# A change to a kernel

A Trainium2 kernel in raw Bass. Each change is traced through the code before it is run; then its result is given, and at the end why.

## The inputs

From the reference program:

~~~python
kernel_name = 'mk_sandwich_d1_jaxref_r4_ce00f2'
~~~

The reference program's inputs, by name, type and shape:

~~~text
L0_attn_x: float32 [8, 1024, 256]
L0_attn_norm_w: float32 [256]
L0_attn_in_proj_w: float32 [3080, 256]
L0_attn_conv_w: float32 [2560, 4]
L0_attn_conv_b: float32 [2560]
L0_attn_dt_bias: float32 [8]
L0_attn_A_log: float32 [8]
L0_attn_D_skip: float32 [8]
L0_attn_gnorm_w: float32 [512]
L0_attn_out_proj_w: float32 [256, 512]
L0_ffn_W_up: float32 [1024, 256]
L0_ffn_W_down: float32 [256, 1024]
L0_ffn_W_q: float32 [512, 256]
L0_ffn_keys: float32 [4, 64, 2, 64]
L0_ffn_down_embed: float32 [1024, 256]
L0_ffn_up_embed: float32 [1024, 256]
~~~

## The kernel

This version passes the check below. Parts that the changes do not touch are left out, as marked.

~~~python
from contextlib import ExitStack
import concourse.bass as bass
from concourse import mybir
P = 128
ALU = mybir.AluOpType
ACT = mybir.ActivationFunctionType
BF16 = mybir.dt.bfloat16
F32 = mybir.dt.float32
U32 = mybir.dt.uint32
AX_X = mybir.AxisListType.X
D = 256
DK = D // P
HEADS = 8
HD = 64
G = 128
INNER = HEADS * HD
XBC = INNER + 2 * HEADS * G
PROJ = INNER + XBC + HEADS
TAPS = 4
CHUNK = 128
CH = 2
# ... lines 22 to 24 left out
XP, BP = INNER // TOK, HEADS // 2
# ... lines 26 to 39 left out
    def __init__(self, sem, per=1):
        self.sem, self.per = sem, per
    def at(self, group, k=0):
        return group * self.per + k + 1
def later(group):
    return not (isinstance(group, int) and group == 0)
# ... lines 46 to 48 left out
    def one(self):
        self.n += 1
        return 1
    def restart(self):
        self.n = 0
def sandwich(nc, x, in_wT, norm_w, conv_w, conv_b, dt_bias, A_log, D_skip, gnorm_w, out_wT,
# ... lines 55 to 59 left out
    with ExitStack() as ctx:
        def sb(name, shape, dt=F32):
            return ctx.enter_context(nc.sbuf_tensor(name, shape, dt))
        def sem(name):
            return ctx.enter_context(nc.semaphore(name))
        def sig(name, per=1):
            return Sig(sem(name), per)
# ... lines 67 to 77 left out
        head_c = sb("head_c", [P, 3, HEADS])
        neg_a = sb("neg_a", [P, HEADS])
        tri = sb("tri", [P, P])
        ones = sb("ones", [P, P])
        ident = sb("ident", [P, P])
        ident_b = sb("ident_b", [P, P], BF16)
        zero_b = sb("zero_b", [P, P], BF16)
        mask_b = sb("mask_b", [P, 4, P], BF16)
        keep_tab = sb("keep_tab", [P, 2, NG])
        half_neg = sb("half_neg", [P, 2 * CH])
        x_in = sb("x_in", [P, CH, D])
        x_res = sb("x_res", [P, CH, D])
        u = sb("u", [P, CH, D])
        hn = sb("hn", [P, CH, D])
        hT = sb("hT", [P, DK, TOK])
        halo_sum = sb("halo_sum", [P, TILES, TAPS - 1])
        halo_part = sb("halo_part", [P, TILES, TAPS - 2])
        acc = sb("acc", [P, 2, 2, TOK])
        halo = sb("halo", [P, TILES, TAPS - 1])
        xbcT = sb("xbcT", [P, TILES, TOK])
        keep = sb("keep", [P, 2])
        dtp = sb("dtp", [P, CH, HEADS])
        dt0 = sb("dt0", [P, CH, HEADS])
        dt1 = sb("dt1", [P, CH, HEADS])
        dt2 = sb("dt2", [P, CH, HEADS])
        dte = sb("dte", [P, CH, HEADS])
        dte2 = sb("dte2", [P, CH, HEADS])
# ... lines 105 to 111 stand in the diff
        lnst = sb("lnst", [P, CH, 6])
        mv1 = sb("mv1", [P, CH, 2])
        mv2 = sb("mv2", [P, CH, 2])
        mv3 = sb("mv3", [P, CH, 2])
        rs12 = sb("rs12", [P, 2 * CH])
        shift12 = sb("shift12", [P, 2 * CH])
        neg_mean = sb("neg_mean", [P, CH])
        neg_mean4 = sb("neg_mean4", [P, CH])
        shift4 = sb("shift4", [P, CH])
        ve = sb("ve", [P, 2 * CH])
        ve3 = sb("ve3", [P, CH])
        ve4 = sb("ve4", [P, CH])
        vey = sb("vey", [P, CH])
        sumst = sb("sumst", [P, CH, 6])
        resst = sb("resst", [P, CH, 6])
        rsy = sb("rsy", [P, CH])
        rs3 = sb("rs3", [P, CH])
        rs4 = sb("rs4", [P, CH])
        Xt = sb("Xt", [P, INNER])
        Xdt = sb("Xdt", [P, INNER])
        Xw = sb("Xw", [P, INNER])
        DX = sb("DX", [P, INNER])
        Btok = sb("Btok", [P, HEADS, G])
        Ldec = sb("Ldec", [P, HEADS, CHUNK])
        sL = sb("sL", [P, HEADS, CHUNK])
# ... lines 137 to 162 left out
        Em = sb("Em", [P, CH * RH, XD, KEYS])
        W = sb("W", [P, EXPERTS])
        WT = sb("WT", [P, ET, P])
        f = sb("f", [P, CH, D])
        fst = sb("fst", [P, CH, 6])
        mvf = sb("mvf", [P, CH, 2])
        vf = sb("vf", [P, CH])
        rsf = sb("rsf", [P, CH])
        banks = [ctx.enter_context(nc.psum_tensor(f"bank{i}", [P, 512], F32)) for i in range(6)]
        ring, pairb, yb, f0 = banks[0:2], banks[2:4], banks[4], banks[5]
        fA = ctx.enter_context(nc.psum_tensor("products", [P, EXPERTS], F32))
        loaded_c = sem("loaded_c")
        loaded_in, loaded_out, loaded_w = sem("loaded_in"), sem("loaded_out"), sem("loaded_w")
        consts = sem("consts")
        folded = sem("folded")
        simw_ps, simw_sb = sem("simw_ps"), sem("simw_sb")
        x_loaded, xres_loaded = sem("x_loaded"), sem("xres_loaded")
        x_read = sig("x_read")
        stored = sem("stored")
        own_dve, own_act, own_pool = sem("own_dve"), sem("own_act"), sem("own_pool")
        arrived_dve, arrived_act, arrived_pool = sem("arrived_dve"), sem("arrived_act"), sem("arrived_pool")
# ... lines 184 to 189 stand in the diff
        conv_done, silu_done = sig("conv_done", TILES), sig("silu_done", PAIRS)
        rows_ps, decay_done = sig("rows_ps", 2 * CH), sig("decay_done", 2 * CH)
        X_ps, X_sb, z_ps, z_done = sig("X_ps", CH), sig("X_sb", CH), sig("z_ps", CH), sig("z_done", CH)
        Bt_ps, Bt_sb = sig("Bt_ps", 2 * CH), sig("Bt_sb", 2 * CH)
        sc_ps, sL_done = sig("sc_ps", 2 * CH), sig("sL_done", 2 * CH)
        Yi_ps, Yi_read = sig("Yi_ps", CH), sig("Yi_read", CH)
        Xdt_done, Xw_done, DX_done = sig("Xdt_done", CH), sig("Xw_done", CH), sig("DX_done", CH)
        S_ps, H_scaled, H_done, H_kept = sig("S_ps", CH), sig("H_scaled", CH), sig("H_done", CH), sig("H_kept")
        bounds_done = sig("bounds_done")
        Yn_ps, Yn_read = sig("Yn_ps", CH), sig("Yn_read", CH)
        y_done, sq_done = sig("y_done", CH), sig("sq_done", CH)
        yT_ps, yT_sb = sig("yT_ps", CH), sig("yT_sb", CH)
        rooty, out_ps, out_read = sig("rooty"), sig("out_ps", CH), sig("out_read")
        stats3, root3, stats4, root4 = sig("stats3"), sig("root3"), sig("stats4"), sig("root4")
        h2_done, h2T_ps, h2T_sb, xres_read = sig("h2_done"), sig("h2T_ps"), sig("h2T_sb"), sig("xres_read")
        sim_ps, sim_sb = sig("sim_ps", CH), sig("sim_sb", CH)
        A_ps = sig("A_ps", CH)
        up_ps, up_done = sig("up_ps", FT // 2), sig("up_done", FT // 2)
        earg_done, ee_done, rden_done = sig("earg_done", CH), sig("ee_done"), sig("rden_done")
        E_done, P_done, Zs_done = (sig(n, CH * RH) for n in ("E_done", "P_done", "Zs_done"))
        Z_done = sig("Z_done", CH * RH)
        clz_done, cls_done = sig("clz_done", CH), sig("cls_done", CH)
        W_part, W_done = sig("W_part", CH * (RH - 1)), sig("W_done", CH)
        WT_ps, WT_sb = sig("WT_ps", 2 * CH), sig("WT_sb", 2 * CH)
        out_part, f_ps, f_sb, x1_kept = sig("out_part"), sig("f_ps"), sig("f_sb"), sig("x1_kept")
        down_ps = sig("down_ps", CH)
        statsf, rootf, o_done = sig("statsf"), sig("rootf"), sig("o_done")
        block = ctx.enter_context(nc.Block())
        def bc(ap, axis, n):
            return ap.unsqueeze(axis).to_broadcast([*ap.shape[:axis], n, *ap.shape[axis:]])
        def heads3(ap):
            return ap.rearrange("p (h d) -> p h d", h=HEADS)
        @block.sync
# ... lines 223 to 245 left out
                    sp.dma_start(x_in[:], xv[g + 1]).then_inc(x_loaded, 16)
            def store(e):
                sp.wait_ge(o_done.sem, o_done.at(e))
                sp.dma_start(ov[e], f[:]).then_inc(stored, 16)
            rows_of(0, True)
            rows_of(1, True)
            with sp.Fori(2, NG - 1) as g:
                rows_of(g, True)
                store(g - 2)
            rows_of(NG - 1, False)
            store(NG - 3)
            store(NG - 2)
            store(NG - 1)
            sp.wait_ge(stored, 16 * NG)
        @block.gpsimd
        def _(pool):
            own = Steps()
            nc.gpsimd.memset(tri[:], 1.0).then_inc(own_pool, own.one())
            nc.gpsimd.memset(ones[:], 1.0).then_inc(own_pool, own.one())
            nc.gpsimd.memset(ident[:], 0.0).then_inc(own_pool, own.one())
            nc.gpsimd.memset(mask_b[:], 0.0).then_inc(own_pool, own.one())
# ... lines 267 to 272 stand in the diff
            nc.gpsimd.memset(keep_tab[:, 1], -FLT_MAX).then_inc(own_pool, own.one())
            pool.wait_ge(own_pool, own.n)
            nc.gpsimd.memset(keep_tab[:, :, 0:NG:SEQ], 0.0).then_inc(own_pool, own.one())
            nc.gpsimd.affine_select(out=tri[:], in_=tri[:], compare_op=ALU.is_ge, fill=0.0,
                                   base=0, pattern=[[1, P]], channel_multiplier=-1)\
                .then_inc(own_pool, own.one())
            nc.gpsimd.affine_select(out=mask_b[:], in_=mask_b[:], compare_op=ALU.is_ge, fill=MASKED,
                                   base=0, pattern=[[0, 4], [1, P]], channel_multiplier=-1)\
                .then_inc(own_pool, own.one())
# ... lines 282 to 287 stand in the diff
            pool.sem_clear(own_pool)
            own.restart()
            def mixer_norm(g):
                pool.wait_ge(stats1.sem, stats1.at(g))
                pool.sem_inc(arrived_pool, 1)
                nc.gpsimd.tensor_scalar(ve[:, 0:CH], mv1[:, :, 1], EPS, None, ALU.add).then_inc(own_pool, own.one())
                nc.gpsimd.tensor_scalar(ve[:, CH:], mv1[:, :, 1], 1.0 + EPS, EPS * EPS, ALU.mult, ALU.add)\
                    .then_inc(own_pool, own.one())
                pool.wait_ge(own_pool, own.n)
                if later(g):
                    pool.wait_ge(hn_done.sem, hn_done.at(g - 1))
                    pool.wait_ge(u_done.sem, u_done.at(g - 1))
                nc.gpsimd.tensor_tensor(rs12[:], ve[:], half_neg[:], ALU.pow).then_inc(own_pool, own.one())
                pool.sem_inc(arrived_pool, 1)
                nc.gpsimd.tensor_scalar(neg_mean[:], mv1[:, :, 0], -1.0, None, ALU.mult).then_inc(own_pool, own.one())
                pool.wait_ge(own_pool, own.n)
                nc.gpsimd.tensor_tensor(shift12[:].rearrange("p (n c) -> p n c", n=2),
                                        rs12[:].rearrange("p (n c) -> p n c", n=2), bc(neg_mean[:], 1, 2), ALU.mult)\
                    .then_inc(root1.sem, 1)
            def mixer_halo(g):
                pool.wait_ge(halo_kept.sem, halo_kept.at(g))
                if later(g):
                    pool.wait_ge(conv_done.sem, conv_done.at(g - 1, TILES - 1))
                nc.gpsimd.tensor_tensor(halo_sum[:], halo[:], cw[:, :, 0:1].to_broadcast([P, TILES, TAPS - 1]), ALU.mult)\
                    .then_inc(own_pool, own.one())
                nc.gpsimd.tensor_tensor(halo_part[:], halo[:, :, 1:], cw[:, :, 1:2].to_broadcast([P, TILES, TAPS - 2]),
                                        ALU.mult).then_inc(own_pool, own.one())
                pool.wait_ge(own_pool, own.n)
                nc.gpsimd.tensor_tensor(halo_sum[:, :, 0:2], halo_sum[:, :, 0:2], halo_part[:], ALU.add)\
                    .then_inc(own_pool, own.one())
                pool.wait_ge(own_pool, own.n)
                nc.gpsimd.tensor_tensor(halo_part[:, :, 0:1], halo[:, :, 2:3], cw[:, :, 2:3], ALU.mult)\
                    .then_inc(own_pool, own.one())
                pool.wait_ge(own_pool, own.n)
                nc.gpsimd.tensor_tensor(halo_sum[:, :, 0:1], halo_sum[:, :, 0:1], halo_part[:, :, 0:1], ALU.add)\
                    .then_inc(own_pool, own.one())
                pool.wait_ge(own_pool, own.n)
                nc.gpsimd.tensor_tensor(halo_sum[:], halo_sum[:], bc(cb[:], 2, TAPS - 1), ALU.add)\
                    .then_inc(halo_summed.sem, 1)
            def mixer_dt_abs(g):
                pool.wait_ge(dt_sb.sem, dt_sb.at(g))
                nc.gpsimd.tensor_tensor(dt0[:], dtp[:], bc(head_c[:, 0, :], 1, CH), ALU.add)\
                    .then_inc(own_pool, own.one())
                pool.wait_ge(own_pool, own.n)
                nc.gpsimd.tensor_scalar(dt2[:], dt0[:], 0.0, 2.0, ALU.max, ALU.mult).then_inc(own_pool, own.one())
                pool.wait_ge(own_pool, own.n)
                nc.gpsimd.tensor_tensor(dt1[:], dt2[:], dt0[:], ALU.subtract).then_inc(dt_abs.sem, 1)
            def mixer_dt(g):
                pool.wait_ge(dte_done.sem, dte_done.at(g))
                pool.sem_inc(arrived_pool, 1)
                nc.gpsimd.tensor_scalar(dt1[:], dte[:], 2.0, None, ALU.add).then_inc(own_pool, own.one())
                pool.wait_ge(own_pool, own.n)
                nc.gpsimd.tensor_tensor(dts[:], dt1[:], minus1[:], ALU.pow).then_inc(own_pool, own.one())
                pool.wait_ge(own_pool, own.n)
                nc.gpsimd.tensor_tensor(dt1[:], dts[:], dte[:], ALU.mult).then_inc(own_pool, own.one())
                pool.wait_ge(own_pool, own.n)
                nc.gpsimd.tensor_tensor(dte2[:], dt1[:], dt1[:], ALU.mult).then_inc(own_pool, own.one())
                pool.wait_ge(own_pool, own.n)
                nc.gpsimd.tensor_scalar(dta[:], dte2[:], 2.0 / 17, 2.0 / 15, ALU.mult, ALU.add)\
                    .then_inc(own_pool, own.one())
                for n in (13, 11, 9, 7, 5, 3, 1):
                    pool.wait_ge(own_pool, own.n)
                    nc.gpsimd.tensor_tensor(dta[:], dta[:], dte2[:], ALU.mult).then_inc(own_pool, own.one())
                    pool.wait_ge(own_pool, own.n)
                    nc.gpsimd.tensor_scalar(dta[:], dta[:], 2.0 / n, None, ALU.add).then_inc(own_pool, own.one())
                pool.wait_ge(own_pool, own.n)
                nc.gpsimd.tensor_tensor(dta[:], dta[:], dt1[:], ALU.mult).then_inc(own_pool, own.one())
                nc.gpsimd.tensor_scalar(dt2[:], dt2[:], 0.5, None, ALU.mult).then_inc(own_pool, own.one())
                pool.wait_ge(own_pool, own.n)
                if later(g):
                    pool.wait_ge(Xw_done.sem, Xw_done.at(g - 1, CH - 1))
                nc.gpsimd.tensor_tensor(dts[:], dta[:], dt2[:], ALU.add).then_inc(own_pool, own.one())
# ... lines 360 to 366 stand in the diff
                if later(g):
                    pool.wait_ge(decay_done.sem, decay_done.at(g - 1, 2 * CH - 1))
# ... lines 369 to 374 stand in the diff
                    pool.wait_ge(H_done.sem, H_done.at(g - 1, CH - 1))
                    pool.wait_ge(Yi_ps.sem, Yi_ps.at(g - 1, CH - 1))
                pool.sem_inc(arrived_pool, 1)
                nc.gpsimd.tensor_scalar(H[:], H[:], keep[:, 0:1], keep[:, 1:2], ALU.min, ALU.max)\
                    .then_inc(H_kept.sem, 1)
            def mixer_scale(g, c):
                pool.wait_ge(X_sb.sem, X_sb.at(g, c))
                if c or later(g):
                    pool.wait_ge(Yn_ps.sem, Yn_ps.at(g, c - 1))
                pool.wait_ge(da_done.sem, da_done.at(g))
                nc.gpsimd.tensor_tensor(heads3(Xdt[:]), heads3(Xt[:]), bc(dts[:, c, :], 2, HD), ALU.mult)\
                    .then_inc(Xdt_done.sem, 1)
                pool.wait_ge(Xdt_done.sem, Xdt_done.at(g, c))
                pool.wait_ge(ecum_done.sem, ecum_done.at(g))
                if c or later(g):
                    pool.wait_ge(S_ps.sem, S_ps.at(g, c - 1))
                nc.gpsimd.tensor_tensor(heads3(Xw[:]), heads3(Xdt[:]), bc(ecum[:, 1, c, :], 2, HD), ALU.mult)\
                    .then_inc(Xw_done.sem, 1)
            def mixer_decay(g, c):
                if c == 0:
                    pool.wait_ge(H_kept.sem, H_kept.at(g))
# ... lines 396 to 399 left out
                nc.gpsimd.tensor_tensor(heads3(H[:]), heads3(H[:]), bc(ecum[:, 2, c, :], 2, HD), ALU.mult)\
                    .then_inc(H_scaled.sem, 1)
            def mixer_skip(g, c):
# ... lines 403 to 405 left out
                nc.gpsimd.tensor_tensor(DX[:].rearrange("p (h d) -> p h d", h=HEADS),
                                        Xt[:].rearrange("p (h d) -> p h d", h=HEADS),
                                        bc(head_c[:, 2, :], 2, HD), ALU.mult).then_inc(DX_done.sem, 1)
            def mixer_root_y(g):
                pool.wait_ge(sq_done.sem, sq_done.at(g, CH - 1))
                pool.sem_inc(arrived_pool, 1)
                nc.gpsimd.tensor_scalar(vey[:], ssq[:], 1.0 / INNER, EPS, ALU.mult, ALU.add)\
# ... lines 413 to 415 left out
            def tail_root(t, stats, mv, scratch, dst, done):
                pool.wait_ge(stats.sem, stats.at(t))
                pool.sem_inc(arrived_pool, 1)
                nc.gpsimd.tensor_scalar(scratch[:], mv[:, :, 1], EPS, None, ALU.add).then_inc(own_pool, own.one())
                pool.wait_ge(own_pool, own.n)
                nc.gpsimd.tensor_tensor(dst[:], scratch[:], half_neg[:, 0:CH], ALU.pow).then_inc(done.sem, 1)
            def tail_root4(t):
# ... lines 423 to 425 left out
                pool.sem_inc(arrived_pool, 1)
                nc.gpsimd.tensor_scalar(ve4[:], mv3[:, :, 1], EPS, None, ALU.add).then_inc(own_pool, own.one())
                nc.gpsimd.tensor_scalar(neg_mean4[:], mv3[:, :, 0], -1.0, None, ALU.mult).then_inc(own_pool, own.one())
# ... lines 429 to 431 left out
                nc.gpsimd.tensor_tensor(shift4[:], rs4[:], neg_mean4[:], ALU.mult).then_inc(root4.sem, 1)
            def weigh(e, c, *heads):
                for h in heads:
# ... lines 435 to 441 left out
                    nc.gpsimd.tensor_tensor(Em[:, k], bc(ee[:, k, 0:XD], 2, KEYS),
                                            bc(ee[:, k, XD:XD + KEYS], 1, XD), ALU.mult).then_inc(E_done.sem, 1)
            def collect(e, c, *heads):
                flat = [Em[:, c * RH + h].rearrange("p a b -> p (a b)") for h in range(RH)]
                for h in heads:
# ... lines 447 to 451 left out
                    if h >= 2:
                        pool.wait_ge(W_part.sem, W_part.at(e, c * (RH - 1) + h - 2))
                    nc.gpsimd.tensor_tensor(W[:], flat[0] if h == 1 else W[:], flat[h], ALU.add)\
                        .then_inc(W_part.sem, 1)
                    if h == RH - 1:
                        pool.wait_ge(cls_done.sem, cls_done.at(e, c))
                        pool.wait_ge(W_part.sem, W_part.at(e, c * (RH - 1) + RH - 2))
                        nc.gpsimd.tensor_tensor(W[:, EXPERTS - 1:], W[:, EXPERTS - 1:], clsum[:, c:c + 1], ALU.add)\
                            .then_inc(W_done.sem, 1)
            def do_group(g, e, f, n):
                a, b, c = g is not None, e is not None, f is not None
                if a:
                    mixer_dt_abs(g)
                if b:
                    tail_root4(e)
                if c:
                    collect(f, 0, 2, 3)
                if a:
                    mixer_dt(g)
                    mixer_keep(g)
                if c:
# ... lines 473 to 478 stand in the diff
                if a:
                    mixer_scale(g, 0)
                    mixer_skip(g, 0)
                if b:
                    weigh(e, 0, 0)
                if a:
                    mixer_decay(g, 0)
                if b:
                    weigh(e, 0, 1, 2, 3)
                if c:
                    tail_root(f, statsf, mvf, vf, rsf, rootf)
                if a:
                    mixer_scale(g, 1)
                    mixer_skip(g, 1)
                    mixer_decay(g, 1)
                if b:
                    weigh(e, 1, 0, 1)
                if a:
                    mixer_root_y(g)
                if b:
# ... lines 499 to 516 left out
        @block.scalar
        def _(act):
            own = Steps()
            act.wait_ge(loaded_c, 16 * 9)
            nc.scalar.activation(neg_a[:], head_c[:, 1, :], ACT.Exp).then_inc(own_act, own.one())
            act.wait_ge(own_act, own.n)
            nc.scalar.mul(neg_a[:], neg_a[:], -1.0).then_inc(own_act, own.one())
            for k in range(DK):
                act.wait_ge(simw_ps, k + 1)
                nc.scalar.activation(w_sim[:, k, :], ring[k][:, :], ACT.Copy).then_inc(own_act, own.one())
            act.wait_ge(own_act, own.n)
            act.sem_inc(simw_sb, 1)
# ... lines 529 to 541 left out
            def mixer_u(g):
# ... lines 543 to 550 left out
                act.sem_inc(x_read.sem, 1)
            def mixer_hT(g):
# ... lines 553 to 555 left out
                nc.scalar.activation(hT[:], yb[:].rearrange("p (k t) -> p k t", k=DK), ACT.Copy)\
                    .then_inc(hT_sb.sem, 1)
            def mixer_dt(g):
                act.wait_ge(dt_ps.sem, dt_ps.at(g))
                if later(g):
                    act.wait_ge(da_done.sem, da_done.at(g - 1))
                nc.scalar.activation(dtp[:], yb[:, 0:CH * HEADS].rearrange("p (c h) -> p c h", c=CH), ACT.Copy)\
# ... lines 563 to 566 left out
            def silu(g, j):
                act.wait_ge(conv_done.sem, conv_done.at(g, 2 * j + 1))
                nc.scalar.activation(xbcT[:, 2 * j:2 * j + 2, :], acc[:, j % 2], ACT.Silu)\
                    .then_inc(silu_done.sem, 1)
            def mixer_pair(g, j):
                r = j % 2
                ps = ring[j % 2]
                act.wait_ge(pair_ps.sem, pair_ps.at(g, j))
                if j == 0:
                    act.wait_ge(halo_summed.sem, halo_summed.at(g))
                nc.scalar.activation(halo[:, 2 * j:2 * j + 2, :],
                                     ps[:].rearrange("p (a t) -> p a t", a=2)[:, :, TOK - TAPS + 1:], ACT.Copy)\
                    .then_inc(halo_taken.sem, 1)
                if j >= 2 or later(g):
                    act.wait_ge(silu_done.sem, silu_done.at(g, j - 2))
                for a in range(2):
                    t = 2 * j + a
                    last = nc.scalar.activation(acc[:, r, a], ps[:, a * TOK:(a + 1) * TOK], ACT.Identity,
                                                scale=cw[:, t, TAPS - 1:TAPS], bias=cb[:, t:t + 1])
                last.then_inc(pair_begun.sem, 1)
            def mixer_cum(g):
# ... lines 588 to 596 stand in the diff
                    act.wait_ge(H_done.sem, H_done.at(g - 1, CH - 1))
                nc.scalar.activation(ecum[:], cum[:], ACT.Exp).then_inc(ecum_done.sem, 1)
            def mixer_decay(g, c):
                for q in range(2):
                    act.wait_ge(rows_ps.sem, rows_ps.at(g, 2 * c + q))
                    k = 2 * c + q
                    if k >= 2 or later(g):
                        act.wait_ge(sL_done.sem, sL_done.at(g, k - 2))
                    for i in range(4):
                        h = 4 * q + i
                        last = nc.scalar.activation(Ldec[:, h, :], pairb[q][:, i * P:(i + 1) * P], ACT.Exp,
                                                    bias=ncum[:, c, h:h + 1])
                    last.then_inc(decay_done.sem, 1)
            def mixer_move(g, c):
                act.wait_ge(X_ps.sem, X_ps.at(g, c))
                if c or later(g):
                    act.wait_ge(Xw_done.sem, Xw_done.at(g, c - 1))
                if c or later(g):
                    act.wait_ge(DX_done.sem, DX_done.at(g, c - 1))
                nc.scalar.activation(Xt[:], ring[c][:], ACT.Copy).then_inc(X_sb.sem, 1)
            def mixer_B(g, c):
                for q in range(2):
# ... lines 619 to 621 left out
                    nc.scalar.activation(Btok[:, 4 * q:4 * q + 4, :],
                                         pairb[q][:].rearrange("p (h t) -> p h t", h=4), ACT.Copy)\
# ... lines 624 to 635 left out
            def mixer_yT(g, c):
# ... lines 637 to 639 left out
                nc.scalar.activation(yT[:], pairb[c][:], ACT.Copy).then_inc(yT_sb.sem, 1)
# ... lines 641 to 647 left out
            def tail_keep(t):
# ... lines 649 to 651 left out
                nc.scalar.activation(x1_late[:], x1[:], ACT.Copy).then_inc(x1_kept.sem, 1)
            def tail_h2T(t):
# ... lines 654 to 656 left out
                nc.scalar.activation(h2T[:], yb[:].rearrange("p (k t) -> p k t", k=DK), ACT.Copy)\
                    .then_inc(h2T_sb.sem, 1)
            def ffn_sim(e, c):
# ... lines 660 to 662 left out
                nc.scalar.activation(sim[:, c].rearrange("p a h k -> p (a h k)"), yb[:], ACT.Copy)\
                    .then_inc(sim_sb.sem, 1)
            def ffn_up(e, j):
# ... lines 666 to 668 left out
                nc.scalar.activation(hid[:, 2 * j:2 * j + 2, :], yb[:].rearrange("p (a t) -> p a t", a=2), ACT.Silu)\
# ... lines 670 to 686 left out
            def ffn_WT(e, c):
                for q in range(2):
# ... lines 689 to 693 left out
                    nc.scalar.activation(WT[:, 4 * q:4 * q + 4, :],
                                         pairb[q][:].rearrange("p (h t) -> p h t", h=4), ACT.Copy)\
                        .then_inc(WT_sb.sem, 1)
            def ffn_out(e):
# ... lines 698 to 700 left out
                nc.scalar.activation(f[:], f0[:].rearrange("p (c d) -> p c d", c=CH), ACT.Copy).then_inc(f_sb.sem, 1)
# ... lines 702 to 799 left out
        @block.vector
        def _(dve):
# ... lines 802 to 805 left out
            for k in range(DK):
                last = V.tensor_scalar(w_in[:, k, :], w_in[:, k, :], nw[:, k:k + 1], None, ALU.mult)
                last.then_inc(own_dve, own.one())
            dve.wait_ge(own_dve, own.n)
            dve.sem_inc(folded, 1)
# ... lines 811 to 833 left out
            def mixer_conv(g, j):
# ... lines 835 to 840 left out
                for a in range(2):
                    t = 2 * j + a
                    V.scalar_tensor_tensor(acc[:, r, a, 0:TAPS - 1], ps[:, a * TOK:a * TOK + TAPS - 1],
                                           cw[:, t, TAPS - 1:TAPS], halo_sum[:, t, :], ALU.mult, ALU.add)\
                        .then_inc(own_dve, own.one())
                before = [0, 0]
                for k in range(TAPS - 1):
                    ahead = TAPS - 1 - k
                    for a in range(2):
# ... lines 850 to 852 left out
                        ins = V.scalar_tensor_tensor(acc[:, r, a, ahead:], ps[:, a * TOK:(a + 1) * TOK - ahead],
                                                     cw[:, t, k:k + 1], acc[:, r, a, ahead:], ALU.mult, ALU.add)
# ... lines 855 to 859 left out
            def mixer_scores(g, c):
                for q in range(2):
# ... lines 862 to 865 left out
                    V.tensor_tensor(sL[:, 4 * q:4 * q + 4, :], pairb[q][:].rearrange("p (h t) -> p h t", h=4),
                                    Ldec[:, 4 * q:4 * q + 4, :], ALU.mult).then_inc(sL_done.sem, 1)
            def mixer_state(g, c):
# ... lines 869 to 872 left out
                V.tensor_tensor(heads3(yv[:, c]), heads3(ring[1 - c][:]), bc(ecum[:, 0, c, :], 2, HD), ALU.mult)\
                    .then_inc(Yi_read.sem, 1)
            def mixer_step(g, c):
                dve.wait_ge(H_scaled.sem, H_scaled.at(g, c))
                dve.wait_ge(S_ps.sem, S_ps.at(g, c))
                V.tensor_tensor(H[:], H[:], ring[c][:], ALU.add).then_inc(H_done.sem, 1)
            def mixer_gate(g, c):
                dve.wait_ge(Yi_read.sem, Yi_read.at(g, c))
                dve.wait_ge(Yn_ps.sem, Yn_ps.at(g, c))
                V.tensor_tensor(yv[:, c], yv[:, c], yb[:], ALU.add).then_inc(Yn_read.sem, 1)
                dve.wait_ge(Yn_read.sem, Yn_read.at(g, c))
                dve.wait_ge(z_done.sem, z_done.at(g, c))
                V.tensor_tensor(yv[:, c], yv[:, c], zs[:, c], ALU.mult).then_inc(y_done.sem, 1)
            def tail_sum(t):
# ... lines 887 to 891 left out
                for c in range(CH):
                    last = V.scalar_tensor_tensor(v[:, c, :], pairb[0][:, c * D:(c + 1) * D], rsy[:, c:c + 1],
                                                  u[:, c, :], ALU.mult, ALU.add)
# ... lines 895 to 902 left out
            def tail_residual(t):
                dve.wait_ge(root3.sem, root3.at(t))
                for c in range(CH):
                    V.tensor_scalar(v[:, c, :], v[:, c, :], mv2[:, c, 0:1], rs3[:, c:c + 1],
                                    ALU.subtract, ALU.mult).then_inc(own_dve, own.one())
# ... lines 908 to 912 left out
                V.tensor_tensor(x1[:], v[:], x_res[:], ALU.add).then_inc(xres_read.sem, 1)
# ... lines 914 to 920 left out
            def ffn_best(e, c):
                dve.wait_ge(sim_sb.sem, sim_sb.at(e, c))
                dve.sem_inc(arrived_dve, 1)
# ... lines 924 to 933 left out
                V.tensor_tensor(rows[:, :, 0:XD], sim[:, c, 0, :, 0:XD], bc(s8[:, c, 0, :, 0], 2, XD),
                                ALU.subtract).then_inc(own_dve, own.one())
                for s in range(2):
                    at = XD + KEYS + s * TOP
                    V.tensor_tensor(rows[:, :, at:at + TOP], s8[:, c, s], bc(s8[:, c, s, :, 0], 2, TOP),
                                    ALU.subtract).then_inc(own_dve, own.one())
                V.tensor_tensor(rows[:, :, XD:XD + KEYS], sim[:, c, 1], bc(s8[:, c, 1, :, 0], 2, KEYS),
                                ALU.subtract).then_inc(earg_done.sem, 1)
                if c == CH - 1:
# ... lines 943 to 945 left out
                    V.tensor_scalar(cmask[:], i8b[:], float(XD), None, ALU.is_ge).then_inc(own_dve, own.one())
            def ffn_choose(e):
# ... lines 948 to 950 left out
                for first, rows, n in CAND:
                    V.tensor_tensor(prod[:, :, at:at + rows * n].rearrange("p h (r n) -> p h r n", n=n),
                                    bc(top_x[:, :, first:first + rows], 3, n), bc(top_y[:, :, 0:n], 2, rows),
                                    ALU.mult).then_inc(own_dve, own.one())
# ... lines 955 to 959 left out
                V.tensor_tensor(chosen[:], prod[:], bc(p8[:, :, TOP - 1], 2, NC), ALU.is_ge)\
                    .then_inc(own_dve, own.one())
                dve.wait_ge(own_dve, own.n)
                V.tensor_tensor(psel[:], chosen[:], prod[:], ALU.mult).then_inc(own_dve, own.one())
                dve.wait_ge(own_dve, own.n)
                V.tensor_reduce(den[:], psel[:], AX_X, ALU.add).then_inc(own_dve, own.one())
# ... lines 966 to 970 left out
                for first, rows, n in CAND:
                    V.tensor_tensor(masked[:, :, at:at + rows * n].rearrange("p h (r n) -> p h r n", n=n),
                                    psel[:, :, at:at + rows * n].rearrange("p h (r n) -> p h r n", n=n),
                                    bc(cmask[:, :, first:first + rows], 3, n), ALU.mult).then_inc(own_dve, own.one())
# ... lines 975 to 977 left out
            def ffn_last(e, c):
# ... lines 979 to 982 left out
                V.scalar_tensor_tensor(clz[:, c], clz[:, c], last_a[:, 0:1], bc(rden[:, c], 2, NC),
                                       ALU.mult, ALU.mult).then_inc(clz_done.sem, 1)
            def ffn_mask(e, c, *heads):
                for h in heads:
# ... lines 987 to 989 left out
                    V.scalar_tensor_tensor(flat, flat, p8[:, k, TOP - 1:TOP], flat, ALU.is_ge, ALU.mult)\
                        .then_inc(P_done.sem, 1)
            def ffn_times(e, c, *heads):
                for h in heads:
# ... lines 994 to 996 left out
                    V.tensor_tensor(flat, flat, fA[:], ALU.mult).then_inc(Z_done.sem, 1)
# ... lines 998 to 1005 left out
            def ffn_store(e):
                dve.wait_ge(rootf.sem, rootf.at(e))
                for c in range(CH):
                    V.tensor_scalar(f[:, c, :], f[:, c, :], mvf[:, c, 0:1], rsf[:, c:c + 1],
                                    ALU.subtract, ALU.mult).then_inc(own_dve, own.one())
                dve.wait_ge(own_dve, own.n)
                dve.wait_ge(x1_kept.sem, x1_kept.at(e))
                V.tensor_tensor(f[:], f[:], x1_late[:], ALU.add).then_inc(o_done.sem, 1)
# ... lines 1014 to 1084 left out
            for k in range(INNER // P):
                V.tensor_scalar(w_out[:, k, :], w_out[:, k, :], gw[:, k:k + 1], None, ALU.mult)\
                    .then_inc(own_dve, own.one())
            dve.wait_ge(own_dve, own.n)
            dve.sem_inc(folded, 1)
# ... lines 1090 to 1097 left out
        @block.tensor
        def _(pe):
            mm = nc.tensor.matmul
            pe.wait_ge(consts, 1)
            pe.wait_ge(loaded_c, 16 * 9)
            for k in range(DK):
                for s in range(2 * RH):
                    last = mm(ring[k][:, s * KEYS:(s + 1) * KEYS], hid[0:64, s, k * P:(k + 1) * P],
# ... lines 1106 to 1110 left out
            def mixer_hT(g, e):
# ... lines 1112 to 1114 left out
                elif later(g):
                    pe.wait_ge(cum_sb.sem, cum_sb.at(g - 1))
                for c in range(CH):
                    for k in range(DK):
                        last = nc.tensor.transpose(yb[:, k * TOK + c * P:k * TOK + (c + 1) * P],
                                                   hn[:, c, k * P:(k + 1) * P], ident[:])
                last.then_inc(hT_ps.sem, 1)
            def mixer_dt(g):
# ... lines 1123 to 1125 left out
                for c in range(CH):
                    for k in range(DK):
                        last = mm(yb[:, c * HEADS:(c + 1) * HEADS], hT[:, k, c * P:(c + 1) * P],
                                  w_in[:, k, INNER + XBC:], start=k == 0, stop=k == DK - 1)
                last.then_inc(dt_ps.sem, 1)
            def mixer_pair(g, j):
                if j == 0:
                    pe.wait_ge(hT_sb.sem, hT_sb.at(g))
                    if later(g):
                        pe.wait_ge(Yi_read.sem, Yi_read.at(g - 1, CH - 1))
                elif j == 1:
                    if later(g):
                        pe.wait_ge(H_done.sem, H_done.at(g - 1, CH - 1))
                elif j in (4, 5):
                    pe.wait_ge(z_done.sem, z_done.at(g, j - 4))
                else:
                    pe.wait_ge(conv_done.sem, conv_done.at(g, 2 * j - 3))
                for a in range(2):
                    at = INNER + (2 * j + a) * P
                    for k in range(DK):
                        last = mm(ring[j % 2][:, a * TOK:(a + 1) * TOK], w_in[:, k, at:at + P], hT[:, k, :],
                                  start=k == 0, stop=k == DK - 1)
                last.then_inc(pair_ps.sem, 1)
            def mixer_cum(g, e):
                pe.wait_ge(da_done.sem, da_done.at(g))
# ... lines 1151 to 1158 stand in the diff
                for k in range(DK):
                    last = mm(ring[c][:], hT[:, k, c * P:(c + 1) * P], w_in[:, k, 0:INNER],
# ... lines 1161 to 1166 stand in the diff
                    elif c:
                        pe.wait_ge(sL_done.sem, sL_done.at(g, q))
                    elif later(g):
                        if q == 0:
                            pe.wait_ge(out_read.sem, out_read.at(g - 1))
                        else:
                            pe.wait_ge(yT_sb.sem, yT_sb.at(g - 1, CH - 1))
# ... lines 1174 to 1180 stand in the diff
                pe.wait_ge(silu_done.sem, silu_done.at(g, XP - 1))
                if c == 0:
                    pe.wait_ge(conv_done.sem, conv_done.at(g, TILES - 3))
                else:
                    pe.wait_ge(Yi_read.sem, Yi_read.at(g, 0))
                for i in range(INNER // P):
                    last = nc.tensor.transpose(ring[c][:, i * P:(i + 1) * P],
                                               xbcT[:, i, c * P:(c + 1) * P], ident[:])
                last.then_inc(X_ps.sem, 1)
            def mixer_B(g, c):
                pe.wait_ge(silu_done.sem, silu_done.at(g, XP + BP - 1))
                for q in range(2):
                    pe.wait_ge(decay_done.sem, decay_done.at(g, 2 * c + q))
                    for i in range(4):
                        last = nc.tensor.transpose(pairb[q][:, i * P:(i + 1) * P],
                                                   xbcT[:, INNER // P + 4 * q + i, c * P:(c + 1) * P], ident[:])
                    last.then_inc(Bt_ps.sem, 1)
            def mixer_Yi(g, c):
                pe.wait_ge(silu_done.sem, silu_done.at(g, PAIRS - 1))
                if c == 0:
                    pe.wait_ge(H_kept.sem, H_kept.at(g))
# ... lines 1202 to 1204 left out
                for h in range(HEADS):
                    last = mm(ring[1 - c][:, h * HD:(h + 1) * HD],
                              xbcT[:, INNER // P + HEADS + h, c * P:(c + 1) * P], H[:, h * HD:(h + 1) * HD],
                              start=True, stop=True)
                last.then_inc(Yi_ps.sem, 1)
            def mixer_scores(g, c):
                for q in range(2):
                    pe.wait_ge(Bt_sb.sem, Bt_sb.at(g, 2 * c + q))
                    for i in range(4):
                        h = 4 * q + i
                        last = mm(pairb[q][:, i * P:(i + 1) * P], xbcT[:, INNER // P + h, c * P:(c + 1) * P],
                                  xbcT[:, INNER // P + HEADS + h, c * P:(c + 1) * P], start=True, stop=True)
                    last.then_inc(sc_ps.sem, 1)
            def mixer_S(g, c):
                pe.wait_ge(Xw_done.sem, Xw_done.at(g, c))
                pe.wait_ge(X_sb.sem, X_sb.at(g, c))
                for h in range(HEADS):
                    last = mm(ring[c][:, h * HD:(h + 1) * HD], Btok[:, h, :], Xw[:, h * HD:(h + 1) * HD],
                              start=True, stop=True)
                last.then_inc(S_ps.sem, 1)
            def mixer_Yn(g, c, e, n):
# ... lines 1226 to 1231 left out
                else:
                    pe.wait_ge(cum_sb.sem, cum_sb.at(g))
                pe.wait_ge(DX_done.sem, DX_done.at(g, c))
                mm(yb[:], ident[:], DX[:], start=True, stop=False)
                pe.wait_ge(Xdt_done.sem, Xdt_done.at(g, c))
                pe.wait_ge(sL_done.sem, sL_done.at(g, 2 * c + 1))
                for h in range(HEADS):
                    last = mm(yb[:, h * HD:(h + 1) * HD], sL[:, h, :], Xdt[:, h * HD:(h + 1) * HD],
                              start=False, stop=h == HEADS - 1)
                last.then_inc(Yn_ps.sem, 1)
            def mixer_yT(g, c):
                pe.wait_ge(y_done.sem, y_done.at(g, c))
                pe.wait_ge(sL_done.sem, sL_done.at(g, 2 * (CH - 1) + c))
                for i in range(INNER // P):
                    last = nc.tensor.transpose(pairb[c][:, i * P:(i + 1) * P], yv[:, c, i * P:(i + 1) * P],
                                               ident[:])
                last.then_inc(yT_ps.sem, 1)
            def mixer_out(g, c):
                pe.wait_ge(folded, 2)
                pe.wait_ge(yT_sb.sem, yT_sb.at(g, c))
                for i in range(INNER // P):
                    last = mm(pairb[0][:, c * D:(c + 1) * D], yT[:, i * P:(i + 1) * P], w_out[:, i, :],
                              start=i == 0, stop=i == INNER // P - 1)
                last.then_inc(out_ps.sem, 1)
            def tail_h2T(t, g):
# ... lines 1257 to 1261 left out
                for c in range(CH):
                    for k in range(DK):
                        last = nc.tensor.transpose(yb[:, k * TOK + c * P:k * TOK + (c + 1) * P],
                                                   hn[:, c, k * P:(k + 1) * P], ident[:])
                last.then_inc(h2T_ps.sem, 1)
            def ffn_sim(e, c):
# ... lines 1268 to 1271 left out
                for k in range(DK):
                    last = mm(yb[:], h2T[:, k, c * P:(c + 1) * P], w_sim[:, k, :], start=k == 0, stop=k == DK - 1)
                last.then_inc(sim_ps.sem, 1)
            def ffn_A(e, c):
                if c or later(e):
                    pe.wait_ge(Z_done.sem, Z_done.at(e, c * RH - 1))
                for q in range(2):
                    for k in range(DK):
                        last = mm(fA[:, q * 512:(q + 1) * 512], h2T[:, k, c * P:(c + 1) * P],
# ... lines 1281 to 1283 left out
            def ffn_up(e, j, g=None):
                if j == 0:
                    pe.wait_ge(sim_sb.sem, sim_sb.at(e, 1))
                elif g is not None:
                    pe.wait_ge(cum_sb.sem, cum_sb.at(g))
                else:
                    pe.wait_ge(up_done.sem, up_done.at(e, j - 1))
                for a in range(2):
                    for k in range(DK):
                        last = mm(yb[:, a * TOK:(a + 1) * TOK], w_up[:, k, (2 * j + a) * P:(2 * j + a + 1) * P],
                                  h2T[:, k, :], start=k == 0, stop=k == DK - 1)
                last.then_inc(up_ps.sem, 1)
            def ffn_WT(e, c, g):
                pe.wait_ge(W_done.sem, W_done.at(e, c))
                for q in range(2):
# ... lines 1299 to 1304 left out
                    for i in range(4):
                        last = nc.tensor.transpose(pairb[q][:, i * P:(i + 1) * P],
                                                   W[:, (4 * q + i) * P:(4 * q + i + 1) * P], ident[:])
                    last.then_inc(WT_ps.sem, 1)
            def ffn_down(e, c):
                if c == 0:
# ... lines 1311 to 1313 left out
                    mm(f0[:], zero_b[:], mask_b[:].rearrange("p h t -> p (h t)"), start=True, stop=False)
                for i in range(FT):
                    last = mm(f0[:, c * D:(c + 1) * D], hid[:, i, c * P:(c + 1) * P], w_down[:, i, :],
                              start=False, stop=False)
                last.then_inc(down_ps.sem, 1)
            def ffn_out(e, c):
                for q in range(2):
                    pe.wait_ge(WT_sb.sem, WT_sb.at(e, 2 * c + q))
                    for i in range(4):
                        last = mm(f0[:, c * D:(c + 1) * D], WT[:, 4 * q + i, :], w_ue[:, 4 * q + i, :], start=False,
# ... lines 1324 to 1449 left out
~~~

## The check

Each version is built for the chip and then run in the instruction-level simulator with its race detector on. The run must end, and the outputs must be finite and agree with the reference within bounds. A version can fail by a data race, a semaphore race, a deadlock, NaN or inf, wrong values, a read of memory that it has not written, or a refusal by the build. The simulator fills memory that was never written with NaN and refuses most reads of bytes that still belong to an earlier tile. The race detector takes semaphore waits and drains, with what follows from them, as order. Queue order serves between TensorE's matmuls and transposes, except in the row-tile case below; on another engine it does not order a compute instruction's write after an earlier compute instruction's read, whatever the distance. It also counts as data races, when nothing orders them, two engines on one PSUM bank and 32-partition quadrant, reads included; two matmuls from different row tiles of one tiling mode into one bank and quadrant; and two Pool instructions in which different Q7 cores both read or both write the same 16 partitions, the cores being counted from each operand's start partition. A wait on an engine's compute instruction covers its earlier compute instructions. Most reads of SBUF or PSUM bytes last written under another tensor's name are refused, padding included.

## Change 1, to the kernel above

~~~diff
--- before.py
+++ after.py
@@ -105,7 +105,11 @@
         dta = sb("dta", [P, CH, HEADS])
         minus1 = sb("minus1", [P, CH, HEADS])
         dts = sb("dts", [P, CH, HEADS])
-        da = sb("da", [P, CH, HEADS])
+        da = sb("da", [P, 4, 2 * CH * HEADS])
+        cumT = sb("cumT", [P, P])
+        cum_rest = sb("cum_rest", [P, P])
+        cum_parts = sb("cum_parts", [P, P], BF16)
+        pick = sb("pick", [P, CH * HEADS], BF16)
         cum = sb("cum", [P, 3, CH, HEADS])
         ecum = sb("ecum", [P, 3, CH, HEADS])
         ncum = sb("ncum", [P, CH, HEADS])
@@ -184,6 +188,7 @@
         stats1, root1, u_done = sig("stats1"), sig("root1"), sig("u_done")
         hn_done, hT_ps, hT_sb = sig("hn_done"), sig("hT_ps"), sig("hT_sb")
         dt_ps, dt_sb, dt_abs, dte_done, da_done = (sig(n) for n in ("dt_ps", "dt_sb", "dt_abs", "dte_done", "da_done"))
+        parts_done = sig("parts_done")
         cum_ps, cum_sb, cum_diff, ecum_done = (sig(n) for n in ("cum_ps", "cum_sb", "cum_diff", "ecum_done"))
         pair_ps, pair_begun = sig("pair_ps", PAIRS), sig("pair_begun", PAIRS)
         halo_taken, halo_kept, halo_summed = sig("halo_taken", PAIRS), sig("halo_kept"), sig("halo_summed")
@@ -267,6 +272,8 @@
             nc.gpsimd.memset(zero_b[:], 0.0).then_inc(own_pool, own.one())
             nc.gpsimd.memset(halo[:], 0.0).then_inc(own_pool, own.one())
             nc.gpsimd.memset(H[:], 0.0).then_inc(own_pool, own.one())
+            nc.gpsimd.memset(da[:], 0.0).then_inc(own_pool, own.one())
+            nc.gpsimd.memset(pick[:], 0.0).then_inc(own_pool, own.one())
             nc.gpsimd.memset(minus1[:], -1.0).then_inc(own_pool, own.one())
             nc.gpsimd.memset(half_neg[:], -0.5).then_inc(own_pool, own.one())
             nc.gpsimd.memset(keep_tab[:, 0], FLT_MAX).then_inc(own_pool, own.one())
@@ -282,6 +289,11 @@
             nc.gpsimd.affine_select(out=ident[:], in_=ident[:], compare_op=ALU.not_equal, fill=1.0,
                                    base=0, pattern=[[-1, P]], channel_multiplier=1)\
                 .then_inc(own_pool, own.one())
+            for block in range(3):
+                pool.wait_ge(own_pool, own.n)
+                nc.gpsimd.affine_select(out=pick[:], in_=pick[:], compare_op=ALU.not_equal, fill=1.0,
+                                       base=-32 * (block + 1), pattern=[[-1, CH * HEADS]], channel_multiplier=1)\
+                    .then_inc(own_pool, own.one())
             pool.wait_ge(own_pool, own.n)
             nc.gpsimd.tensor_copy(ident_b[:], ident[:]).then_inc(consts, 1)
             pool.wait_ge(own_pool, own.n)
@@ -360,7 +372,10 @@
                 pool.wait_ge(own_pool, own.n)
                 if later(g):
                     pool.wait_ge(rows_ps.sem, rows_ps.at(g - 1, 2 * CH - 1))
-                nc.gpsimd.tensor_tensor(da[:], dts[:], bc(neg_a[:], 1, CH), ALU.mult).then_inc(da_done.sem, 1)
+                nc.gpsimd.tensor_tensor(dta[:], dts[:], bc(neg_a[:], 1, CH), ALU.mult).then_inc(own_pool, own.one())
+                pool.wait_ge(own_pool, own.n)
+                nc.gpsimd.tensor_copy(da[:, :, 0:CH * HEADS], bc(dta[:].rearrange("p c h -> p (c h)"), 1, 4))\
+                    .then_inc(da_done.sem, 1)
             def mixer_cum(g):
                 pool.wait_ge(cum_sb.sem, cum_sb.at(g))
                 nc.gpsimd.tensor_tensor(cum[:, 1], cum[:, 2], cum[:, 0], ALU.subtract).then_inc(own_pool, own.one())
@@ -369,6 +384,19 @@
                 pool.wait_ge(own_pool, own.n)
                 pool.sem_inc(arrived_pool, 1)
                 nc.gpsimd.tensor_scalar(ncum[:], cum[:, 0], -1.0, None, ALU.mult).then_inc(cum_diff.sem, 1)
+            def mixer_parts(g):
+                if later(g):
+                    pool.wait_ge(rows_ps.sem, rows_ps.at(g - 1, 2 * CH - 1))
+                nc.gpsimd.tensor_copy(cum_parts[:], cumT[:]).then_inc(own_pool, own.one())
+                pool.wait_ge(own_pool, own.n)
+                nc.gpsimd.tensor_tensor(cum_rest[:], cumT[:], cum_parts[:], ALU.subtract).then_inc(own_pool, own.one())
+                pool.wait_ge(own_pool, own.n)
+                nc.gpsimd.tensor_copy(cum_parts[64:], cum_rest[64:]).then_inc(own_pool, own.one())
+                pool.wait_ge(own_pool, own.n)
+                nc.gpsimd.tensor_tensor(cum_rest[96:], cum_rest[96:], cum_parts[96:], ALU.subtract)\
+                    .then_inc(own_pool, own.one())
+                pool.wait_ge(own_pool, own.n)
+                nc.gpsimd.tensor_copy(cum_parts[96:], cum_rest[96:]).then_inc(parts_done.sem, 1)
             def mixer_keep(g):
                 pool.wait_ge(bounds_done.sem, bounds_done.at(g))
                 if later(g):
@@ -473,6 +501,7 @@
                     collect(f, 1, 1, 2, 3)
                 if a:
                     mixer_cum(g)
+                    mixer_parts(g)
                 if n is not None:
                     mixer_norm(n)
                     mixer_halo(n)
@@ -588,9 +617,10 @@
                 act.wait_ge(cum_ps.sem, cum_ps.at(g))
                 if later(g):
                     act.wait_ge(ecum_done.sem, ecum_done.at(g - 1))
+                    act.wait_ge(parts_done.sem, parts_done.at(g - 1))
                 nc.scalar.activation(cum[:, 0:3:2],
-                                     yb[:, 0:2 * CH * HEADS].rearrange("p (a c h) -> p a c h", a=2, c=CH), ACT.Copy)\
-                    .then_inc(cum_sb.sem, 1)
+                                     yb[:, 0:2 * CH * HEADS].rearrange("p (a c h) -> p a c h", a=2, c=CH), ACT.Copy)
+                nc.scalar.activation(cumT[:], yb[:, P:2 * P], ACT.Copy).then_inc(cum_sb.sem, 1)
             def mixer_exp(g):
                 act.wait_ge(cum_diff.sem, cum_diff.at(g))
                 if later(g):
@@ -1151,8 +1181,9 @@
                 if e is not None:
                     pe.wait_ge(up_done.sem, up_done.at(e, 1))
                 n = CH * HEADS
-                mm(yb[:, 0:n], tri[:], da[:].rearrange("p c h -> p (c h)"), start=True, stop=True)
-                mm(yb[:, n:2 * n], ones[:], da[:].rearrange("p c h -> p (c h)"), start=True, stop=True)\
+                mm(yb[:, 0:n], tri[:], da[:, 0, 0:n], start=True, stop=True)
+                mm(yb[:, n:2 * n], ones[:], da[:, 0, 0:n], start=True, stop=True)
+                mm(yb[:, P:2 * P], da[:].rearrange("p a b -> p (a b)"), tri[:], start=True, stop=True)\
                     .then_inc(cum_ps.sem, 1)
             def mixer_z(g, c):
                 pe.wait_ge(conv_done.sem, conv_done.at(g, 2 * (2 + c) + 1))
@@ -1161,6 +1192,8 @@
                               start=k == 0, stop=k == DK - 1)
                 last.then_inc(z_ps.sem, 1)
             def mixer_rows(g, c, f):
+                if c == 0:
+                    pe.wait_ge(parts_done.sem, parts_done.at(g))
                 for q in range(2):
                     if c == 0 and f is not None:
                         pe.wait_ge(WT_sb.sem, WT_sb.at(f, CH + q))
@@ -1174,7 +1207,8 @@
                     mm(pairb[q][:], ident_b[:], mask_b[:].rearrange("p h t -> p (h t)"), start=True, stop=False)
                     for i in range(4):
                         h = 4 * q + i
-                        last = mm(pairb[q][:, i * P:(i + 1) * P], da[:, c, h:h + 1].to_broadcast([P, P]), tri[:],
+                        k = c * HEADS + h
+                        last = mm(pairb[q][:, i * P:(i + 1) * P], pick[:, k:k + 1].to_broadcast([P, P]), cum_parts[:],
                                   start=False, stop=i == 3)
                     last.then_inc(rows_ps.sem, 1)
             def mixer_X(g, c):
~~~

### Trace

1. The diff, hunk by hunk.
- Buffers: `da` grows to [P, 4, 32]; new `cumT`, `cum_rest` (fp32 [P, P]), `cum_parts` (bf16 [P, P]), `pick` (bf16 [P, 16]).
- Semaphores: one new signal, `parts_done`.
- Pool setup: memsets of `da` and `pick` to 0.
- Pool setup: a loop `for block in range(3)` of three `affine_select` on `pick`.
- Pool `mixer_dt`: the product goes to `dta`, then is copied four times into `da[:, :, 0:16]` with `da_done`.
- Pool `mixer_parts`: splits `cumT` into three bf16 parts on partitions 0:128, 64:128, 96:128; increments `parts_done`.
- Pool `do_group`: calls `mixer_parts(g)` after `mixer_cum(g)`.
- Act `mixer_cum`: waits on `parts_done`; `cum_sb` moves to a new copy `yb[:, 128:256]` to `cumT`.
- PE `mixer_cum`: a third matmul into `yb[:, 128:256]`, now carrying `cum_ps`.
- PE `mixer_rows`: waits on `parts_done` for c == 0.
- PE `mixer_rows`: operands become `pick` broadcast and `cum_parts`.

2. The name `block`. Does the loop rebind the `block` used by `@block.scalar`? The loop sits inside `def _(pool)`, so the name is local to that function. No printed line of that function reads `block` otherwise. The outer binding is untouched.

3. Contents of `pick`. From `ident`: `pattern=[[-1, P]], channel_multiplier=1, not_equal, fill=1.0` fills where p − j + base = 0. With base −32, −64, −96 the ones land at p = j + 32, j + 64, j + 96 for j in 0..15. Column 0 has ones at 32, 64, 96; column 15 at 47, 79, 111. Each select is preceded by `pool.wait_ge(own_pool, own.n)`, and the `ident_b` copy that raises `consts` follows another such wait. PE begins with `pe.wait_ge(consts, 1)`, which covers both `pick` and the zeroed `da`.

4. Values. `da` flattened has 128 columns; column 32a + k holds da of head-chunk k for k < 16, zero for 16..31. The matmul `mm(yb[:, P:2 * P], da, tri)` gives out[m, t] = Σ_p da[p, m]·tri[p, t], with tri = 1 for p ≤ t: the cumulative sum, in four copies at partitions k, 32 + k, 64 + k, 96 + k. All 128 partitions are written, so `cumT` is whole. After `mixer_parts`: partitions 32..63 hold hi = bf16(cumT), 64..95 mid = bf16(cumT − hi), 96..127 lo = bf16(cumT − hi − mid). The rows matmul gives out[m, t] = Σ_p pick[p, k]·cum_parts[p, t] = hi + mid + lo, for k = 0 (c=0, h=0) through 15 (c=1, h=7). The old form gave Σ_p da[p, c, h]·tri[p, t], the same sum. Three bf16 parts carry about 24 bits, and unpicked rows are finite and multiplied by zero.

5. PSUM flags. The three `yb` matmuls each have `start=True, stop=True` on disjoint columns 0:16, 16:32, 128:256. The Trainium skill, "PSUM — Partial Sum Buffer", states that a first matmul clears the written-bits of the bank and not the data. None of the three accumulates afterwards, so the earlier results survive. In `pairb[q]` the mask matmul still opens the group over 512 columns and the four bf16 matmuls add onto it.

6. Release of `yb`. `cum_sb` now rides on the second Act copy. A wait on an engine's compute instruction covers its earlier compute instructions, so PE's `pe.wait_ge(cum_sb.sem, cum_sb.at(g))` in `ffn_up` and `mixer_Yn` still follows both reads, and Pool's `mixer_cum` still follows the write of `cum`. One increment per group remains, for `cum_ps` too. Columns 128:256 lie in the same bank as 0:32. The printed guards before the write are `da_done.at(g)`, which descends from `dt_sb` through `dt_abs`, and `up_done.at(e, 1)`; both are reads of that bank that end before the new matmul.

7. `cumT`. Act writes it; Pool reads it twice in `mixer_parts`. `mixer_parts` has no wait on `cum_sb`, but `mixer_cum(g)` just before it in the Pool stream has `pool.wait_ge(cum_sb.sem, cum_sb.at(g))`, value g + 1. For the overwrite, Act waits `parts_done.at(g - 1)` = g: for g = 1 the value 1, raised by the last copy of group 0, which follows waits on both reads. Closed in both directions.

8. `cum_parts` and `cum_rest`. PE reads `cum_parts` after `parts_done.at(g)` = g + 1; c = 1 follows in PE order behind that wait. Pool overwrites after `rows_ps.at(g - 1, 3)` = 4g: 4 for g = 1, 8 for g = 2. That wait also follows PE's wait on `parts_done(g - 1)`, so the last read of `cum_rest[96:]` precedes the next write of `cum_rest`. Inside the function every step after the first waits on `own_pool`.

9. Q7 cores. The Trainium skill, "GPSIMD Engine Reference", warns that consecutive Pool instructions are no barrier between cores. The risky ones start at partitions 64 and 96, where the check counts cores from the start partition. The [64:] copy follows a wait on the subtract, which covers every earlier Pool instruction, the `ncum` write included. The last, `tensor_copy(cum_parts[96:], cum_rest[96:])`, has no Pool wait after it. Do later Pool instructions touch those bytes? `mixer_norm`, `mixer_halo` and `mixer_scale` use `ve`, `halo`, `Xdt` and others, never `cum_rest` or `cum_parts`. The next access is `mixer_parts(g + 1)`, ordered by step 8. If the check counts shared partitions across different tensors, the next `tensor_scalar(ve...)` in `mixer_norm` would conflict; its wording speaks of accesses to the same memory, and this remains the open point.

10. `da` and `dta`. The new write of `dta` follows `pool.wait_ge(own_pool, own.n)` after `dts = dta + dt2`. The copy reads `dta` and raises `da_done`. The next group's first write, `tensor_scalar(dta[:], dte2[:], ...)`, comes after own waits on later Pool instructions, which cover that copy. `da` is read only by PE `mixer_cum(g)`; the rewrite waits `rows_ps.at(g - 1, 3)`, a later PE instruction, covering those matmuls.

11. Deadlock. PE rows(g) needs `parts_done(g)`, which needs `cum_sb(g)`, `decay_done(g - 1)` and `rows_ps(g - 1)`. Act's `mixer_decay(g)` reads `ncum`, which already hangs on `cum_sb(g)`. The PE and Act `do_group` orders are left out, so the place of rows(g, 0) against PE `mixer_cum(g)` is not visible; both waited on `da_done(g)` data and the printed definitions put `mixer_cum` first. Act's wait on `parts_done(g - 1)` depends only on group g − 1 and earlier.

12. Legality and space. Pool touches only SBUF. Both matmul operands are bf16 in rows and fp32 in `mixer_cum`. Growth is 448 + 512 + 512 + 256 + 32 = 1760 bytes per partition. One semaphore is added against the 256 on the core, of which some are reserved. `own.one()` and each increment stay paired; the per-trip clear of `own_pool` is left out.

13. Weighing. No fault is certain on the printed lines. The riskiest new access is the Pool work on `cum_parts[96:]`, closed by the `own_pool` waits, `parts_done.at(g)` on PE and `rows_ps.at(g - 1, 2 * CH - 1)` on Pool. Remaining risks, in order: the core rule of step 9, the unseen order of step 11, space. The forecast is a pass.

Verdict before the run: it passes the check (chance of passing: 72 in 100).

### Result

The version failed with a data race.

~~~text
RaceCondition: Serialization hazard (Pool instruction with Q7 core 0 reading SBUF partitions 96-111 then Pool instruction with Q7 core 6 reading SBUF partitions 96-111): the earlier instruction is Pool instruction #72 and engine Pool is only synchronized with Pool instructions through #71 when the current instruction issues; two Q7 cores both reading, or both writing, the same 16 SBUF partitions at the same time can corrupt data and hang the Pool engine (seen on trn2 hardware). Make the Pool engine wait for the earlier instruction's completion before it issues the current one.
Earlier instruction:
I-246 :  PL TensorCopy wait:S[own_pool]>=39 out=[dt.bfloat16@cum_parts_set+12288:[[128, 32], [1, 128]]] in=[dt.float32@cum_rest_set+12288:[[128, 32], [1, 128]]]  update:S[parts_done]++1
Current instruction:
I-249 :  PL TensorScalarPtr out=[dt.float32@ve_set:[[4, 128], [1, 2]]] in=[dt.float32@mv1_set+1:[[4, 128], [2, 2]], 0.00001] op0=AluOpType.add reverse0=False op1=AluOpType.bypass reverse1=False apply_transpose=False is_tensor_scalar_addr=False is_scalar_tensor_tensor=False is_tensor_tensor_scan=False negate_second_output=False  update:S[own_pool]++1
~~~

## Trying a fix

Step 9 left this open and named the pair: Pool instruction #72 is the `cum_parts[96:]` copy, core 0 on partitions 96-111; the current one is the `ve` add in `mixer_norm`, core 6. Pool is synchronized only through #71, so it must wait for `parts_done` after the copy.

~~~diff
--- before.py
+++ after.py
@@ -398,4 +398,5 @@
                 pool.wait_ge(own_pool, own.n)
                 nc.gpsimd.tensor_copy(cum_parts[96:], cum_rest[96:]).then_inc(parts_done.sem, 1)
+                pool.wait_ge(parts_done.sem, parts_done.at(g))
             def mixer_keep(g):
                 pool.wait_ge(bounds_done.sem, bounds_done.at(g))
~~~

The copy is the only raiser of `parts_done`, once per group, so a wait for g + 1 completes with it and every later Pool instruction starts behind it. The other partial accesses, `cum_parts[64:]` and `cum_rest[96:]`, already have `own_pool` waits on both sides. The wait depends on earlier Pool work alone, so it adds no cycle. What remains is the order in left-out lines and values, neither reached by the first run's report. Chance of passing: 85 in 100.

The patched version passed the check.

The run confirms that the added `parts_done` wait closes the reported hazard and that no second fault was hidden behind it; nothing was run on a chip. The patch cures the fault, since cores now finish the last copy before `mixer_norm` issues. It gives up only the overlap of that copy with later Pool work and keeps the whole change.

## Why change 1 failed

The rule comes from the check's statement: two Q7 cores that both read, or both write, the same 16 partitions without order race, whatever the tensors. In the passing kernel the printed Pool operands all start at partition 0, so each core kept its own partitions and `mixer_norm` needed no such wait.

The message says that such an overlap can corrupt data and hang the Pool engine, as seen on trn2 hardware.

The trace in hindsight. Step 9 named both instructions and then let them go. It asked "Do later Pool instructions touch those bytes?" and claimed of the check that "its wording speaks of accesses to the same memory". That is false: the check speaks of cores that "both read or both write the same 16 partitions, the cores being counted from each operand's start partition", with no condition on bytes or tensors. By that wording, counting the cores of both operands would have settled the point that the step left open.

Step 13 is false in calling this access "closed by the `own_pool` waits": they precede the copy, and the two other waits it cites do not hold `mixer_norm`. The patched version supplies the missing wait after the copy. The counts in steps 3, 8 and 12 stand. The trace named no second fault.

To carry over. When a change brings together Pool instructions whose operands start at different partitions, count each operand's cores from its own start, and compare the reads with the reads and the writes with the writes by partition, not by tensor. Where different cores both read, or both write, the same 16 partitions, the check requires the earlier instruction's completion to be ordered before the later one issues, for example by a Pool wait that covers it.
